# A change to a kernel

A Trainium2 kernel in raw Bass. Each change is traced through the code before it is run; then its result is given, and at the end why.

## The inputs

The reference program's inputs, by name, type and shape:

~~~text
x: float32 [4, 256, 128]
ctx_1024: float32 [4, 512, 128]
L0_attn_Wq: float32 [128, 128]
L0_attn_bq: float32 [128]
L0_attn_Wk: float32 [128, 128]
L0_attn_bk: float32 [128]
L0_attn_Wv: float32 [128, 128]
L0_attn_bv: float32 [128]
L0_attn_Wo: float32 [128, 128]
L0_attn_bo: float32 [128]
L0_xattn_Wq: float32 [128, 128]
L0_xattn_bq: float32 [128]
L0_xattn_Wk: float32 [128, 128]
L0_xattn_bk: float32 [128]
L0_xattn_Wv: float32 [128, 128]
L0_xattn_bv: float32 [128]
L0_ffn_Wr: float32 [8, 128]
L0_ffn_br: float32 [8]
L0_ffn_W1: float32 [8, 512, 128]
L0_ffn_b1: float32 [8, 512]
L0_ffn_W2: float32 [8, 128, 512]
L0_ffn_b2: float32 [8, 128]
~~~

## The kernel

This version passes the check below. Parts that the changes do not touch are left out, as marked.

~~~python
from contextlib import ExitStack
import concourse.bass as bass
from concourse import mybir
F32 = mybir.dt.float32
BF16 = mybir.dt.bfloat16
I32 = mybir.dt.int32
U32 = mybir.dt.uint32
ALU = mybir.AluOpType
ACT = mybir.ActivationFunctionType
AX = mybir.AxisListType
P = 128
B, S, D = 4, 256, 128
NT = S // P
TILES = B * NT
H = 16
DK = D // H
SK = 512
KT = SK // P
E, FF = 8, 512
FC = FF // P
PARTS = 3
PAIRS = PARTS * PARTS * DK
VW = 32
EPS = 1e-5
DECAY = 0.25
REGION = B * S + P
ROWS = E * REGION + P
LATE = S // P + 1
XW = D + 4
NOBODY = 1 << 20
FT = (B * S - E) // P + E
FT_OFTEN = FT - 2
EBITS, EWORD = 3, 8
RBITS, RWORD = 7, 3
FTE = -(-FT // EWORD) * EWORD
FTR = -(-FT // RWORD) * RWORD
FTP = max(FTE, FTR)
assert E <= 1 << EBITS and ROWS // P <= 1 << RBITS
WBUF = 6
ZBUF = 4
ONES2 = 0x3F803F80
TCOLS = S + 2 * E
SHUT = -1e30
CEIL = 1e30
UNITS = [(0, 0, 4), (0, 4, 4), (1, 0, 8), (0, 8, 4), (0, 12, 4), (1, 8, 8)]
NU = len(UNITS)
KBUF = 3
EBUF = 7
START = [("proj", 0, 0), ("proj", 1, 0), ("rouse", 0, 8), ("max", 0, 0), ("max", 0, 1), ("max", 0, 2),
         ("max", 0, 3), ("shift", 0, 0), ("max", 0, 4), ("max", 0, 5), ("shift", 0, 1)]
ROUND = [("pv", -1, 2), ("max", 1, 0), ("pv", -1, 3), ("evac", -1, 0), ("max", 1, 1), ("x2t", -2, 0),
         ("max", 1, 2), ("turn", -1, 0), ("exp", 0, 0), ("exp", 0, 1), ("back", -1, 0), ("out", -1, 0),
         ("exp", 0, 2), ("norm1", -1, 0), ("proj", 2, 0), ("route", -2, 0), ("exp", 0, 3), ("exp", 0, 4),
         ("x1t", -1, 0), ("exp", 0, 5), ("max", 1, 3), ("q2", -1, 0), ("pv", 0, 0), ("relu", -1, 0),
         ("pv", 0, 1), ("rank", -2, 0), ("shift", 1, 0), ("max", 1, 4), ("max", 1, 5), ("cross", -1, 0),
         ("ctx", 0, 0), ("shift", 1, 1), ("norm2", -1, 0)]
CHAIN = [("pv", -1, 2), ("pv", -1, 3), ("evac", -1, 0), ("turn", -1, 0), ("back", -1, 0), ("out", -1, 0),
         ("x2t", -2, 0), ("warm", -1, 8), ("norm1", -1, 0), ("route", -2, 0), ("x1t", -1, 0),
         ("warm", -1, 2), ("q2", -1, 0), ("rank", -2, 0), ("warm", -1, 1), ("relu", -1, 0), ("cross", -1, 0),
         ("warm", -1, 6), ("norm2", -1, 0), ("x2t", -1, 0), ("warm", -1, 2), ("route", -1, 0),
         ("rank", -1, 0), ("warm", -1, 18)]
def schedule():
    out = list(START)
    for r in range(B):
        out += [(kind, r + rel, u) for kind, rel, u in ROUND if 0 <= r + rel < B and (r > 0 or rel >= 0)]
    return out + [(kind, B + rel, u) for kind, rel, u in CHAIN]
def expert_schedule(first, past):
    out = [("gather", first, 0)]
    for i in range(first, past + 1):
        out += [("gather", i + 1, 0), ("up", i, 0), ("down", i - 1, 0)]
    return [p for p in out if first <= p[1] < past]
USES = {"proj": "mmm", "ctx": "mm", "max": "s", "shift": "m", "exp": "s", "back": "m", "out": "m",
        "x1t": "m", "q2": "m", "relu": "s", "cross": "m", "x2t": "m", "route": "m", "rank": "m",
        "gather": "m", "up": "s", "down": "m"}
def slots(order):
    at = {"s": 0, "m": 0}
    out = {}
    for piece in order:
        for j, ring in enumerate(USES.get(piece[0], "")):
            out[(*piece, j)] = (at[ring] % 2, at[ring] // 2)
            at[ring] += 1
    return out
def decoder_kernel(nc, xtok, xT, ctxT, wts, cols, rows, w1T, w2T, b1c, b2r, tables, out):
    order = schedule()
    spans = [(0, FT_OFTEN), (FT_OFTEN, FT)]
    place = slots(order + expert_schedule(*spans[0]) + expert_schedule(*spans[1]))
    norm_at = {p: n + 1 for n, p in enumerate(q for q in order if q[0] in ("out", "cross"))}
    norms = len(norm_at)
    WQ, WK, WV, WO, XQ, XK, XV, WR = range(8)
    BQ, BK, XBQ, XBK, BV = range(5)
    BO, XBV, BR = range(3)
    parts_dram = nc.dram_tensor("parts_dram", [B, 2, PARTS, DK, H, S], BF16, kind="Internal").ap()
    sorted_dram = nc.dram_tensor("sorted_dram", [ROWS, XW], F32, kind="Internal").ap()
    with ExitStack() as ctx:
        def sb(name, shape, dt=F32):
            return ctx.enter_context(nc.sbuf_tensor(name, shape, dt))
        def psum(name, cols_):
            return ctx.enter_context(nc.psum_tensor(name, [P, cols_], F32))
        def sem(name):
            return ctx.enter_context(nc.semaphore(name))
        w_sb = sb("w_sb", [P, 7 * D + E])
        cols_sb = sb("cols_sb", [P, 5])
        rows_sb = sb("rows_sb", [P, 2 * D + E])
        xT_sb = sb("xT_sb", [P, B * S])
        x_sb = sb("x_sb", [P, TILES, D])
        ctxT_sb = sb("ctxT_sb", [P, B * SK])
# ... lines 107 to 110 left out
        def W(i):
            return w_sb[:, i * D:(i + 1) * D] if i < WR else w_sb[:, WR * D:WR * D + E]
        def R(i):
            return rows_sb[:, i * D:(i + 1) * D] if i < BR else rows_sb[:, BR * D:BR * D + E]
        ident = sb("ident", [P, P])
        identb = sb("identb", [P, P], BF16)
        maskb = sb("maskb", [P, 4, P], BF16)
        before = sb("before", [P, P], BF16)
        onesb = sb("onesb", [P, P], BF16)
        blank = sb("blank", [P, XW])
        mhalf = sb("mhalf", [P, NT])
        ones = sb("ones", [2, S], BF16)
        decay = tab_sb[:, 0:S]
        rank8 = tab_sb[:, S:S + E]
        region = tab_sb[:, S + E:S + 2 * E]
        fills = tab_sb[0:1, S + 2 * E:S + 3 * E]
        lower = tab_sb[0:1, S + 3 * E:S + 3 * E + E * E].rearrange("p (a b) -> p a b", a=E)
        number = tab_sb[0:1, S + 3 * E + E * E:S + 3 * E + E * E + FTP * E].rearrange("p (i e) -> p i e", e=E)
        eplace = tab_sb[0:1, NTAB - 2 * FTP:NTAB - FTP]
        rplace = tab_sb[0:1, NTAB - FTP:NTAB]
        rest = sb("rest", [P, 2, S])
        parts = sb("parts", [P, 2, 2, PARTS, S], BF16)
        qx = sb("qx", [P, B, H, S], BF16)
        kx = sb("kx", [P, B, H, S], BF16)
        vx = sb("vx", [P, KBUF, NT, H, VW])
        mx = sb("mx", [P, 2, H, NT])
# ... lines 137 to 185 left out
        xres = [room[:, at + k * D:at + (k + 1) * D] for k in range(2)]
        token_room = qx[:, :, :, :].rearrange("p b h t -> p (b h t)").bitcast(F32)
        xt = [token_room[:, i * XW:(i + 1) * XW] for i in range(FT)]
        yo = [token_room[:, FT * XW + i * D:FT * XW + (i + 1) * D] for i in range(FT)]
# ... lines 190 to 195 left out
        ps_m = [psum(f"ps_m{i}", 512) for i in range(2)]
        ps_o = psum("ps_o", 1024)
        s_full = [sem(f"s_full{i}") for i in range(2)]
        s_free = [sem(f"s_free{i}") for i in range(2)]
        m_full = [sem(f"m_full{i}") for i in range(2)]
        m_free = [sem(f"m_free{i}") for i in range(2)]
        ring = {"s": (ps_s, s_full, s_free), "m": (ps_m, m_full, m_free)}
        ld_w = sem("ld_w")
        ld_rows = sem("ld_rows")
        ld_qk = sem("ld_qk")
        ld_x0 = sem("ld_x0")
        ld_cols = sem("ld_cols")
        ld_wv = sem("ld_wv")
        ld_xT = sem("ld_xT")
        ld_x = sem("ld_x")
        ld_ctx = [sem(f"ld_ctx{i}") for i in range(2)]
        ld_ffn = sem("ld_ffn")
        stored = [[sem(f"stored{b}_{w}") for w in range(2)] for b in range(B)]
        spread = [[sem(f"spread{b}_{half}") for half in range(2 if b == 0 else 1)] for b in range(B)]
        shifted = [[sem(f"shifted{b}_{u}") for u in range(2)] for b in range(B)]
        pool_done = sem("pool_done")
        consts = sem("consts")
        ones_ready = sem("ones_ready")
        ones_rows = sem("ones_rows")
        residual_ready = sem("residual_ready")
        dve = sem("dve")
        var_ready = sem("var_ready")
        rstd_ready = sem("rstd_ready")
        vx_ready = sem("vx_ready")
        first_part = sem("first_part")
        parts_ready = sem("parts_ready")
        mhi_ready = sem("mhi_ready")
# ... lines 228 to 250 left out
        def filled(eng, name, piece, j=0):
            slot, n = place[(*piece, j)]
            eng.wait_ge(ring[name][1][slot], n + 1)
            return ring[name][0][slot], ring[name][2][slot]
        def taken(eng, name, piece, j=0):
            slot, n = place[(*piece, j)]
            eng.wait_ge(ring[name][2][slot], n + 1)
        def vacant(pe, name, piece, j=0):
            slot, n = place[(*piece, j)]
            if n:
                pe.wait_ge(ring[name][2][slot], n)
            return ring[name][0][slot], ring[name][1][slot]
        def word_values(eng, words, k, bits, per_word, top):
            word = eng.value_load(words[0:1, k:k + 1], min_val=0, max_val=(1 << bits * per_word) - 1)
            return [((word >> bits * i) & ((1 << bits) - 1)).with_bounds(min_val=0, max_val=top)
                    for i in range(per_word)]
        def tile_experts(eng):
            return [e for k in range(FTE // EWORD) for e in word_values(eng, eword32, k, EBITS, EWORD, E - 1)]
        def tile_count(eng):
            return eng.value_load(ntiles32[0:1, 0:1], min_val=0, max_val=FT)
        @block.sync
        def _(sp):
            sp.dma_start(w_sb[:, 0:2 * D], wts[:, 0:2 * D]).then_inc(ld_qk, 16)
            sp.dma_start(w_sb[:, 2 * D:3 * D], wts[:, 2 * D:3 * D]).then_inc(ld_wv, 16)
            sp.dma_start(xT_sb[:, S:2 * S], xT[:, S:2 * S]).then_inc(ld_xT, 16)
            sp.wait_ge(ones_ready, 1)
            sp.dma_start(kx[PAIRS:PAIRS + 2, :, :, :].rearrange("o b h t -> o (b h) t"),
                         ones[:, :].unsqueeze(1).to_broadcast([2, B * H, S])).then_inc(ones_rows, 16)
            span = B * SK // 2
            for piece in order:
                kind, b, u = piece
                if kind == "proj":
                    def store(w, i):
                        sp.dma_start(parts_dram[b, w, i].rearrange("d h t -> h d t"), parts[:, b % 2, w, i, :])\
                            .then_inc(stored[b][w], 16)
                    for w in range(2):
                        sp.wait_ge(first_part, 2 * b + w + 1)
                        store(w, 0)
                    for w in range(2):
                        for i in range(1, PARTS):
                            sp.wait_ge(parts_ready, 4 * b + 2 * w + i)
                            store(w, i)
                    for part in range(2 if b == 0 else 1):
                        n = H // 2 if b == 0 else H
                        heads = slice(part * n, (part + 1) * n)
                        q_rows, k_rows = [parts_dram[b, w, :, :, heads, :].rearrange("i d h t -> i d (h t)") for w in range(2)]
                        sp.wait_ge(stored[b][0], 16 * PARTS)
                        for c in range(PARTS):
                            sp.dma_start(qx[c * PARTS * DK:(c + 1) * PARTS * DK, b, heads, :],
                                         q_rows[c].unsqueeze(0).to_broadcast([PARTS, DK, n * S])).then_inc(spread[b][part], 16)
                        sp.wait_ge(stored[b][1], 16 * PARTS)
                        sp.dma_start(kx[0:PAIRS, b, heads, :], k_rows.rearrange("i d n -> (i d) n").unsqueeze(0)
                                     .to_broadcast([PARTS, PARTS * DK, n * S])).then_inc(spread[b][part], 16)
                    if b == 0:
                        sp.dma_start(tab_sb[:, 0:TCOLS], tables[:, 0:TCOLS]).then_inc(ld_tab, 16)
                        sp.dma_start(tab_sb[0:1, TCOLS:], tables[0:1, TCOLS:]).then_inc(ld_tab, 16)
                        sp.dma_start(xT_sb[:, 2 * S:], xT[:, 2 * S:]).then_inc(ld_xT, 16)
                    if b == 1:
                        sp.dma_start(w_sb[:, 3 * D:], wts[:, 3 * D:]).then_inc(ld_w, 16)
                        sp.dma_start(ctxT_sb[:, 0:span], ctxT[:, 0:span]).then_inc(ld_ctx[0], 16)
                        sp.dma_start(x_sb[:, :, :], xtok.rearrange("(n p) d -> p n d", p=P)).then_inc(ld_x, 16)
                    if b == 2:
                        sp.dma_start(b1_sb[:, :], b1c).then_inc(ld_ffn, 16)
                        sp.wait_ge(blank_ready, 1)
                        sp.dma_start(sorted_dram[E * REGION:, :], blank[:, :]).then_inc(blanked, 16)
                        sp.dma_start(ctxT_sb[:, span:], ctxT[:, span:]).then_inc(ld_ctx[1], 16)
                        sp.dma_start(b2_sb[:, :, :].rearrange("p e d -> p (e d)"), b2r.partition_broadcast(P))\
                            .then_inc(ld_b2, 16)
                if kind == "max" and 0 <= NU * (b - 1) + u < E:
                    e = NU * (b - 1) + u
                    filled(sp, "s", piece)
                    sp.dma_start(w2_sb[:, e, :, :].rearrange("p c d -> p (c d)"), w2T[:, e * FC * D:(e + 1) * FC * D])\
                        .then_inc(ld_ffn, 16)
                if kind == "rank" and b == B - 2:
                    sp.wait_ge(ends_ready, 1)
                    for e in range(E):
                        row = sp.value_load(end32[0:1, e:e + 1], min_val=0, max_val=(E - 1) * REGION + (B - 1) * S)
                        sp.dma_start(sorted_dram[bass.ds(row, LATE * P), :].rearrange("(n p) w -> p n w", p=P),
                                     blank[:, :].unsqueeze(1).to_broadcast([P, LATE, XW])).then_inc(blanked, 16)
                if kind == "shift":
                    taken(sp, "m", piece)
                    heads = slice(u * H // 2, (u + 1) * H // 2)
                    for i in range(2):
                        sp.dma_start(qx[PAIRS + i:PAIRS + i + 1, b, heads, :].rearrange("o h (t q) -> o (h t) q", t=NT),
                                     mshift[:, b % 2, u, i, :]).then_inc(shifted[b][u], 16)
            sp.wait_ge(table_ready, 1)
            experts, blocks = [], []
            def load_w1(i):
                if i == len(experts):
                    experts.extend(word_values(sp, eword32, i // EWORD, EBITS, EWORD, E - 1))
                if i >= WBUF:
                    filled(sp, "s", ("up", i - WBUF, 0))
                sp.dma_start(w1_t[i % WBUF].rearrange("p (a f) -> p a f", a=1),
                             w1T.rearrange("p (e f) -> p e f", e=E)[:, bass.ds(experts[i], 1), :])\
                             .then_inc(w1_full[i % WBUF], 16)
            def load_tokens(i):
                if i == len(blocks):
                    blocks.extend(word_values(sp, rword32, i // RWORD, RBITS, RWORD, E * REGION // P))
                if i == 0:
                    sp.wait_ge(placed, 16 * TILES)
                sp.dma_start(xt[i], sorted_dram[bass.ds(blocks[i] * P, P), :]).then_inc(xt_full[i], 16)
            for i in range(2):
                load_w1(i)
            sp.wait_ge(table_ready, 2)
            for i in range(FT_OFTEN):
                load_tokens(i)
                if i + 2 < FT_OFTEN:
                    load_w1(i + 2)
            with sp.If(tile_count(sp) > FT_OFTEN):
                for i in range(FT_OFTEN, FT):
                    load_w1(i)
                    load_tokens(i)
        @block.gpsimd
        def _(pool):
            pool.dma_start(cols_sb[:, :], cols).then_inc(ld_cols, 16)
            signals = {}
            def own(ins, signal=pool_done):
                signals[signal.name] = signals.get(signal.name, 0) + 1
                ins.then_inc(signal, 1)
                pool.wait_ge(signal, signals[signal.name])
            own(pool.memset(ident[:, :], 0.0))
            own(pool.memset(maskb[:, :, :], 0.0))
            own(pool.affine_select(out=ident[:, :], in_=ident[:, :], compare_op=ALU.not_equal, fill=1.0, base=0,
                                   pattern=[[-1, P]], channel_multiplier=1))
            own(pool.affine_select(out=maskb[:, :, :], in_=maskb[:, :, :], compare_op=ALU.is_ge, fill=SHUT, base=0,
                                   pattern=[[0, 4], [-1, P]], channel_multiplier=1))
            own(pool.tensor_copy(identb[:, :], ident[:, :]), consts)
            pool.dma_start(rows_sb[:, :], rows.partition_broadcast(P)).then_inc(ld_rows, 16)
            own(pool.memset(blank[:, :], 0.0))
            own(pool.memset(blank[:, D:D + 1].bitcast(I32), NOBODY), blank_ready)
            own(pool.memset(mhalf[:, :], -0.5))
            own(pool.memset(x2[:, :, D:XW], 0.0))
            own(pool.iota(x2[:, :, D].bitcast(I32), pattern=[[P, TILES]], base=0, channel_multiplier=1))
            own(pool.memset(onesb[:, :], 1.0))
            own(pool.affine_select(out=before[:, :], in_=onesb[:, :], compare_op=ALU.is_gt, fill=0.0, base=0,
                                   pattern=[[1, P]], channel_multiplier=-1))
            pool.wait_ge(ld_tab, 32)
            own(pool.tensor_copy(regionb[:, :], region[0:1, :]), consts)
            pool.wait_ge(ld_x, 16)
            pool.wait_ge(ld_rows, 16)
            own(pool.tensor_tensor(x_sb[:, :, :], x_sb[:, :, :],
                                   R(BO).unsqueeze(1).to_broadcast([P, TILES, D]), ALU.add), residual_ready)
            for kind, b, u in order:
                if kind in ("out", "cross"):
                    pool.wait_ge(var_ready, norm_at[(kind, b, u)])
                    k = 0 if kind == "out" else 1
                    own(pool.tensor_tensor(rstd[:, k, :], var[:, k, :], mhalf[:, 0:NT], ALU.pow), rstd_ready)
                if kind == "rank":
                    if b == B - 1:
                        pool.wait_ge(blanked, 16 * (E + 1))
                    pool.wait_ge(ranked, b + 1)
                    for n in range(b * NT, (b + 1) * NT):
                        pool.indirect_dma_start(out=sorted_dram, out_offset=bass.IndirectOffsetOnAxis(ap=slot32[:, n:n + 1], axis=0),
                                                in_=x2[:, n, :], in_offset=None).then_inc(placed, 16)
            def write_tile(i):
                pool.wait_ge(yo_ready, i + 1)
                pool.indirect_dma_start(out=out, out_offset=bass.IndirectOffsetOnAxis(
                    ap=xt[i][:, D:D + 1].bitcast(I32), axis=0), in_=yo[i], in_offset=None,
                    bounds_check=B * S - 1, oob_is_err=False).then_inc(done, 16)
            def write_tiles(first, past):
                for i in range(first, past):
                    write_tile(i)
                pool.wait_ge(done, 16 * past)
            pool.wait_ge(table_ready, 1)
            count = tile_count(pool)
            write_tiles(*spans[0])
            with pool.If(count > FT_OFTEN):
                write_tiles(*spans[1])
        @block.scalar
        def _(act):
            act.dma_start(xT_sb[:, 0:S], xT[:, 0:S]).then_inc(ld_x0, 16)
            act.wait_ge(ld_cols, 16)
            for piece in order:
                kind, b, u = piece
                if kind == "proj":
                    if b >= 2:
                        for w in range(2):
                            act.wait_ge(stored[b - 2][w], 16 * PARTS)
                    for w in range(2):
                        y, _f = filled(act, "m", piece, w)
                        act.activation(parts[:, b % 2, w, 0, :], y[:, 0:S], ACT.Identity,
                                       bias=cols_sb[:, BQ + w:BQ + w + 1]).then_inc(first_part, 1)
                    vp, free = filled(act, "m", piece, 2)
                    act.wait_ge(vx_ready, 1)
                    if b >= KBUF:
                        act.wait_ge(pv_done, 4 * (b - KBUF + 1))
                    act.activation(vx[:, b % KBUF, :, :, 0:DK].rearrange("p t h d -> p (t h) d"),
                                   vp[:, 0:NT * D].rearrange("p (t h d) -> p (t h) d", t=NT, h=H), ACT.Copy)\
                                   .then_inc(free, 1)
                if kind == "ctx":
                    k2, free = filled(act, "m", piece, 0)
                    if b >= KBUF:
                        filled(act, "s", ("relu", b - KBUF, 0))
                    act.activation(k2T[:, b % KBUF, :], k2[:, :], ACT.Identity, bias=cols_sb[:, XBK:XBK + 1])\
                        .then_inc(free, 1)
                if kind == "shift":
# ... lines 447 to 450 left out
                if kind == "exp":
                    sc, free = filled(act, "s", piece)
                    k = NU * b + u
                    if k >= EBUF:
                        ob, ou = divmod(k - EBUF, NU)
                        act.wait_ge(pv_done, 4 * ob + (2 if ou < 3 else 4))
                    act.activation(es[:, k % EBUF, :], sc[:, :], ACT.Exp, scale=float(DK) ** -0.5).then_inc(free, 1)
                if kind == "evac":
                    act.wait_ge(pv_done, 4 * b + 4)
# ... lines 460 to 464 left out
                if kind == "back":
                    at, free = filled(act, "m", piece)
                    act.activation(attnT[:, :], at[:, 0:S], ACT.Identity, bias=cols_sb[:, BV:BV + 1]).then_inc(free, 1)
                if kind == "x1t":
                    at, free = filled(act, "m", piece)
                    act.activation(x1T[:, :], at[:, 0:S], ACT.Copy).then_inc(free, 1)
                if kind == "q2":
                    at, free = filled(act, "m", piece)
                    act.activation(q2T[:, :], at[:, 0:S], ACT.Identity, bias=cols_sb[:, XBQ:XBQ + 1]).then_inc(free, 1)
                if kind == "relu":
                    at, free = filled(act, "s", piece)
# ... lines 476 to 484 left out
            def deviation(i):
                act.wait_ge(vart_ready, i + 1)
                act.activation(devt[:, i % ZBUF:i % ZBUF + 1], vart[:, i % ZBUF:i % ZBUF + 1], ACT.Sqrt)\
                    .then_inc(devt_ready, 1)
            def tiles(first, past):
                for piece in expert_schedule(first, past):
                    kind, i, _u = piece
                    if kind == "gather" and i - 3 >= first:
                        deviation(i - 3)
                    if kind == "gather":
# ... lines 495 to 498 left out
                    if kind == "up":
# ... lines 500 to 502 left out
                        for c in range(FC):
                            ins = act.activation(hT[i % 2][:, c * P:(c + 1) * P], at[:, c * P:(c + 1) * P], ACT.Relu,
                                                 bias=b1_sb[:, bass.ds(experts[i] * FC + c, 1)])
                        ins.then_inc(free, 1)
                for i in range(past - 3, past):
                    if i >= first:
                        deviation(i)
            tiles(*spans[0])
            with act.If(count > FT_OFTEN):
                tiles(*spans[1])
        @block.tensor
        def _(pe):
            pe.wait_ge(ld_x0, 16)
            pe.wait_ge(ld_qk, 16)
            def keep_warm(times):
                for _i in range(times):
                    pe.matmul(ps_o[:, 0:512], identb[:, :], maskb[:, :, :], start=True, stop=True)
            for piece in order:
                kind, b, u = piece
                if kind == "proj":
                    if b:
                        pe.wait_ge(ld_xT, 16 if b == 1 else 32)
                    xTb = xT_sb[:, b * S:(b + 1) * S]
                    for w in (WQ, WK):
                        y, full = vacant(pe, "m", piece, w)
                        pe.matmul(y[:, 0:S], W(w), xTb, start=True, stop=True).then_inc(full, 1)
                    if b == 0:
                        pe.wait_ge(ld_wv, 16)
                    v, full = vacant(pe, "m", piece, 2)
                    for t in range(NT):
                        mm = pe.matmul(v[:, t * D:(t + 1) * D], xTb[:, t * P:(t + 1) * P], W(WV), start=True, stop=True)
                    mm.then_inc(full, 1)
                if kind == "ctx":
                    pe.wait_ge(ld_ctx[2 * b // B], 16)
                    pe.wait_ge(ld_w, 16)
                    cT = ctxT_sb[:, b * SK:(b + 1) * SK]
                    k2, full = vacant(pe, "m", piece, 0)
                    pe.matmul(k2[:, :], W(XK), cT, start=True, stop=True).then_inc(full, 1)
                    v, full = vacant(pe, "m", piece, 1)
                    for t in range(KT):
                        mm = pe.matmul(v[:, t * D:(t + 1) * D], cT[:, t * P:(t + 1) * P], W(XV), start=True, stop=True)
                    mm.then_inc(full, 1)
                if kind == "rouse":
                    pe.wait_ge(consts, 1)
                    keep_warm(u)
                if kind == "max":
                    if u == 0 or b == 0 and u == NU // 2:
                        pe.wait_ge(spread[b][u // (NU // 2) if b == 0 else 0], 16 * (PARTS + 1))
                    sc, full = vacant(pe, "s", piece)
                    t, h0, _n = max_unit(u)
                    keys = (t + 1) * P
                    hs = 512 // keys
                    for bank in range(2):
                        o = sc[:, bank * 512:(bank + 1) * 512].rearrange("p (h k) -> p h k", h=hs)
                        pe.matmul(o[:, :, t * P:keys], identb[:, :], maskb[:, 0:hs, :], start=True, stop=False,
                                  skip_group_check=True)
                        for j in range(hs):
                            h = h0 + bank * hs + j
                            mm = pe.matmul(o[:, j, :], qx[0:PAIRS, b, h, t * P:(t + 1) * P], kx[0:PAIRS, b, h, 0:keys],
                                           start=False, stop=(j == hs - 1), skip_group_check=True)
                    mm.then_inc(full, 1)
                if kind == "warm":
                    pe.wait_ge(attn_ready, B)
                    keep_warm(u)
                if kind == "shift":
                    for last in (NU // 2 * (u + 1) - 2, NU // 2 * (u + 1) - 1):
                        taken(pe, "s", ("max", b, last))
                    mt, full = vacant(pe, "m", piece)
                    pe.transpose(mt[0:H, 0:P], mx[:, b % 2, u * H // 2:(u + 1) * H // 2, :].rearrange("p h t -> p (h t)"),
                                 ident[:, :]).then_inc(full, 1)
                if kind == "exp":
                    if u % (NU // 2) == 0:
                        pe.wait_ge(shifted[b][u // (NU // 2)], 32)
                        if b == 0 and u == 0:
                            pe.wait_ge(ones_rows, 16)
                    sc, full = vacant(pe, "s", piece)
                    kt, h0, n = UNITS[u]
                    qs = S - kt * P
                    for j in range(n):
                        h = h0 + j
                        mm = pe.matmul(sc[:, j * qs:(j + 1) * qs], kx[0:PAIRS + 2, b, h, kt * P:(kt + 1) * P],
                                       qx[0:PAIRS + 2, b, h, kt * P:S], start=True, stop=True)
                    mm.then_inc(full, 1)
                if kind == "pv":
                    pe.wait_ge(p_ready, NU * b + (3 if u < 2 else 6))
                    if u == 0:
                        taken(pe, "m", ("proj", b, 0), 2)
                        if b:
                            pe.wait_ge(attn_ready, b)
                    for kt in range(NT):
                        for j in range(4):
# ... lines 594 to 596 left out
                            mm = pe.matmul(ps_o[VW * j:VW * (j + 1), u * S + kt * P:(u + 1) * S], vx[:, b % KBUF, kt, h, :],
                                           es[:, (NU * b + k) % EBUF, at:at + qs], start=(kt == 0), stop=(kt == 1))
                    mm.then_inc(pv_done, 1)
                if kind == "turn":
# ... lines 601 to 612 left out
                if kind == "out":
                    taken(pe, "m", ("back", b, 0))
                    y, full = vacant(pe, "m", piece)
                    for t in range(NT):
                        mm = pe.matmul(y[:, t * D:(t + 1) * D], attnT[:, t * P:(t + 1) * P], W(WO), start=True, stop=True)
                    mm.then_inc(full, 1)
                if kind == "x1t":
# ... lines 620 to 624 left out
                if kind == "q2":
                    taken(pe, "m", ("x1t", b, 0))
                    at, full = vacant(pe, "m", piece)
                    pe.matmul(at[:, 0:S], W(XQ), x1T[:, :], start=True, stop=True).then_inc(full, 1)
                if kind == "relu":
                    taken(pe, "m", ("q2", b, 0))
                    taken(pe, "m", ("ctx", b, 0))
                    at, full = vacant(pe, "s", piece)
                    for k in range(KT):
                        mm = pe.matmul(at[:, k * S:(k + 1) * S], k2T[:, b % KBUF, k * P:(k + 1) * P], q2T[:, :],
                                       start=True, stop=True)
                    mm.then_inc(full, 1)
                if kind == "cross":
# ... lines 638 to 651 left out
                if kind == "route":
                    taken(pe, "m", ("x2t", b, 0))
                    at, full = vacant(pe, "m", piece)
                    for t in range(NT):
                        mm = pe.matmul(at[:, t * E:(t + 1) * E], x2T[:, t * P:(t + 1) * P], W(WR),
                                       start=True, stop=True)
                    mm.then_inc(full, 1)
                if kind == "rank":
# ... lines 660 to 663 left out
                    for t in range(NT + 1):
                        n = b * NT + t
                        o = at[:, t * E:(t + 1) * E]
                        if t < NT:
                            pe.matmul(o, onesb[0:1, :], regionb[0:1, :], start=True, stop=False)
                            pe.matmul(o, before[:, :], hotb[:, n, :], start=False, stop=(n == 0))
                        for m in range(n):
                            mm = pe.matmul(o, onesb[:, :], hotb[:, m, :], start=(m == 0 and t == NT), stop=(m == n - 1))
                    mm.then_inc(full, 1)
            pe.wait_ge(ld_ffn, 16 * (E + 1))
# ... lines 674 to 677 left out
            def tiles(first, past):
                for piece in expert_schedule(first, past):
# ... lines 680 to 684 left out
                    if kind == "up":
# ... lines 686 to 688 left out
                        for c in range(FC):
                            mm = pe.matmul(at[:, c * P:(c + 1) * P], w1_t[i % WBUF][:, c * P:(c + 1) * P], xsT[i % 2],
                                           start=True, stop=True)
                        mm.then_inc(full, 1)
                    if kind == "down":
# ... lines 694 to 704 left out
        def _(v):
            link = [0]
            def mark(ins):
                link[0] += 1
                ins.then_inc(dve, 1)
                return link[0]
            def own(ins):
                v.wait_ge(dve, mark(ins))
            def variance(k):
                for t in range(NT):
                    ins = v.bn_stats(stats[:, t, :], z[k][:, t, :])
                own(ins)
                for t in range(NT):
                    ins = v.bn_aggr(mv[:, k, t, :], stats[:, t, :])
                own(ins)
                v.tensor_scalar(var[:, k, :], mv[:, k, :, 1], EPS, None, ALU.add).then_inc(var_ready, 1)
            def normalise(k, dst, ready):
                for t in range(NT):
                    ins = v.tensor_scalar(dst[:, t, :], z[k][:, t, :], mv[:, k, t, 0:1], rstd[:, k, t:t + 1],
                                          ALU.subtract, ALU.mult)
                ins.then_inc(ready, 1)
            v.memset(ones[:, :].bitcast(U32), ONES2).then_inc(ones_ready, 1)
            v.memset(vx[:, :, :, :, :].rearrange("p b t h w -> p (b t h) w")[:, :, DK + 1:VW], 0.0)
            v.memset(vx[:, :, :, :, :].rearrange("p b t h w -> p (b t h) w")[:, :, DK:DK + 1], 1.0)\
                .then_inc(vx_ready, 1)
            for piece in order:
                kind, b, u = piece
                if kind == "proj":
                    if b == 0:
                        v.wait_ge(ld_cols, 16)
                    if b >= 2:
                        for w in range(2):
                            v.wait_ge(stored[b - 2][w], 16 * PARTS)
                    for w in range(2):
                        p = [parts[:, b % 2, w, i, :] for i in range(PARTS)]
                        y, free = filled(v, "m", piece, w)
                        v.wait_ge(first_part, 2 * b + w + 1)
                        v.scalar_tensor_tensor(out=rest[:, w, :], in0=y[:, 0:S], scalar=cols_sb[:, BQ + w:BQ + w + 1],
                                               in1=p[0], op0=ALU.add, op1=ALU.subtract).then_inc(free, 1)
                        taken(v, "m", piece, w)
                        v.tensor_copy(p[1], rest[:, w, :]).then_inc(parts_ready, 1)
                        v.wait_ge(parts_ready, 4 * b + 2 * w + 1)
                        v.tensor_tensor(p[2], rest[:, w, :], p[1], ALU.subtract).then_inc(parts_ready, 1)
                if kind == "ctx":
                    vp, free = filled(v, "m", piece, 1)
                    v.wait_ge(ld_rows, 16)
                    if b >= KBUF:
                        filled(v, "m", ("cross", b - KBUF, 0))
                    v.tensor_tensor(v2[:, b % KBUF, :, :], vp[:, :].rearrange("p (k d) -> p k d", k=KT),
                                    R(XBV).unsqueeze(1).to_broadcast([P, KT, D]), ALU.add).then_inc(free, 1)
                if kind == "max":
                    sc, free = filled(v, "s", piece)
                    t, h0, n = max_unit(u)
                    if u == 0 and b >= 2:
                        filled(v, "m", ("shift", b - 2, 1))
                    v.tensor_reduce(mx[:, b % 2, h0:h0 + n, t], sc[:, :].rearrange("p (h k) -> p h k", h=n), AX.X,
# ... lines 761 to 767 left out
                if kind == "exp":
# ... lines 769 to 771 left out
                    qs = S - kt * P
                    e = es[:, (NU * b + u) % EBUF, :].rearrange("p (h q) -> p h q", h=nh)
                    v.scalar_tensor_tensor(out=e, in0=e, scalar=CEIL, in1=decay[:, 0:qs].unsqueeze(1).to_broadcast([P, nh, qs]),
                                           op0=ALU.min, op1=ALU.mult).then_inc(p_ready, 1)
                if kind == "turn":
# ... lines 777 to 780 left out
                    for t in range(NT):
                        ins = v.reciprocal(rden[:, t, :], o[:, t, :, DK])
                    own(ins)
                    for t in range(NT):
                        ins = v.tensor_tensor(attn[:, t, :].rearrange("p (h d) -> p h d", h=H), o[:, t, :, 0:DK],
                                              rden[:, t, :].unsqueeze(2).to_broadcast([P, H, DK]), ALU.mult)
                        if t == 0:
                            own(ins)
# ... lines 789 to 815 left out
                if kind == "route":
# ... lines 817 to 819 left out
                    v.tensor_tensor(lg[:, :, :], at[:, 0:NT * E].rearrange("p (t e) -> p t e", t=NT),
                                    R(BR).unsqueeze(1).to_broadcast([P, NT, E]), ALU.add).then_inc(free, 1)
                    taken(v, "m", piece)
                    own(v.tensor_reduce(lgmax[:, :], lg[:, :, :], AX.X, ALU.max))
# ... lines 824 to 828 left out
                    v.tensor_tensor(hotb[:, b * NT:(b + 1) * NT, :], hot[:, :, :],
                                    lgmax[:, :].unsqueeze(2).to_broadcast([P, NT, E]), ALU.is_equal)\
                                    .then_inc(hot_ready, 1)
                if kind == "rank":
# ... lines 833 to 841 left out
            taken(v, "m", ("rank", B - 1, 0))
            own(v.tensor_tensor(more[:, :, :], total[:, :].unsqueeze(2).to_broadcast([1, E, E]),
                                fills.unsqueeze(1).to_broadcast([1, E, E]), ALU.is_gt))
            own(v.tensor_reduce(ntile[:, :], more[:, :, :], AX.X, ALU.add))
            own(v.tensor_tensor(more[:, :, :], lower, ntile[:, :].unsqueeze(1).to_broadcast([1, E, E]), ALU.mult))
            own(v.tensor_reduce(ends[:, :], more[:, :, :], AX.X, ALU.add))
            own(v.tensor_tensor(past[:, :, :], ends[:, :].unsqueeze(1).to_broadcast([1, FTP, E]), number, ALU.is_le))
            own(v.tensor_reduce(texp[:, :], past[:, :, :], AX.X, ALU.add))
            own(v.tensor_tensor(past2[:, :, :], past[:, :, :], ntile[:, :].unsqueeze(1).to_broadcast([1, FTP, E]), ALU.mult))
            own(v.tensor_reduce(tfirst[:, :], past2[:, :, :], AX.X, ALU.add))
            own(v.scalar_tensor_tensor(out=past[:, :, 0], in0=texp[:, :], scalar=E - 1.0, in1=eplace,
# ... lines 853 to 866 left out
            def residual(i):
                v.wait_ge(xt_full[i], 16)
                return v.tensor_tensor(xres[i % 2], xt[i][:, 0:D],
                                       b2_sb[:, bass.ds(experts[i], 1), :].rearrange("p a d -> p (a d)"), ALU.add)
            def normalise_tile(i):
                k = i % ZBUF
                v.wait_ge(devt_ready, i + 1)
                own(v.reciprocal(rstdt[:, k:k + 1], devt[:, k:k + 1]))
                v.tensor_scalar(yo[i], zt[k], mvt[:, k, 0:1], rstdt[:, k:k + 1], ALU.subtract, ALU.mult)\
                    .then_inc(yo_ready, 1)
# ... lines 877 to 898 left out
NTAB = S + 3 * E + E * E + FTP * E + 2 * FTP
def shape_tables(np):
    late = np.arange(S)[None, :] - np.arange(P)[:, None]
    decay = np.where(late >= 0, np.maximum(late, 1).astype(np.float64) ** -DECAY, 0.0)
    e = np.arange(E)
    flat = [E - e, REGION * e, P * e, (e[None, :] <= e[:, None]).ravel(), np.repeat(np.arange(FTP), E),
            1 << EBITS * (np.arange(FTP) % EWORD), 1 << RBITS * (np.arange(FTP) % RWORD)]
    flat = np.concatenate(flat)
    return np.concatenate([decay, np.broadcast_to(flat, (P, flat.size))], axis=1).astype(np.float32)
def max_unit(u):
    half, k = divmod(u, NU // 2)
    return (0, 8 * half, 8) if k == 0 else (1, 8 * half + 4 * (k - 1), 4)
def where(kt, h):
    for k, (t, h0, n) in enumerate(UNITS):
        if t == kt and h0 <= h < h0 + n:
            return k, (h - h0) * (S - kt * P)
def kernel(**inputs):
# ... lines 916 to 935 left out
    for name, v in arrays.items():
        arrays[name] = np.ascontiguousarray(v)
        args.append(nc.dram_tensor(name, v.shape, mybir.dt.from_np(v.dtype), kind="ExternalInput").ap())
    args.append(nc.dram_tensor("out", (B * S, D), F32, kind="ExternalOutput").ap())
# ... lines 940 to 943 left out
~~~

## The check

Each version is built for the chip and then run in the instruction-level simulator with its race detector on. The run must end, and the outputs must be finite and agree with the reference within bounds. A version can fail by a data race, a semaphore race, a deadlock, NaN or inf, wrong values, a read of memory that it has not written, or a refusal by the build. The simulator fills memory that was never written with NaN and refuses most reads of bytes that still belong to an earlier tile.

## Change 1, to the kernel above

~~~diff
--- before.py
+++ after.py
@@ -45,6 +45,7 @@
 UNITS = [(0, 0, 4), (0, 4, 4), (1, 0, 8), (0, 8, 4), (0, 12, 4), (1, 8, 8)]
 NU = len(UNITS)
 KBUF = 3
+SPREADS = 2 * PARTS * PARTS
 EBUF = 7
 START = [("proj", 0, 0), ("proj", 1, 0), ("rouse", 0, 8), ("max", 0, 0), ("max", 0, 1), ("max", 0, 2),
          ("max", 0, 3), ("shift", 0, 0), ("max", 0, 4), ("max", 0, 5), ("shift", 0, 1)]
@@ -89,7 +90,6 @@
     WQ, WK, WV, WO, XQ, XK, XV, WR = range(8)
     BQ, BK, XBQ, XBK, BV = range(5)
     BO, XBV, BR = range(3)
-    parts_dram = nc.dram_tensor("parts_dram", [B, 2, PARTS, DK, H, S], BF16, kind="Internal").ap()
     sorted_dram = nc.dram_tensor("sorted_dram", [ROWS, XW], F32, kind="Internal").ap()
     with ExitStack() as ctx:
         def sb(name, shape, dt=F32):
@@ -210,8 +210,7 @@
         ld_x = sem("ld_x")
         ld_ctx = [sem(f"ld_ctx{i}") for i in range(2)]
         ld_ffn = sem("ld_ffn")
-        stored = [[sem(f"stored{b}_{w}") for w in range(2)] for b in range(B)]
-        spread = [[sem(f"spread{b}_{half}") for half in range(2 if b == 0 else 1)] for b in range(B)]
+        spread = [sem(f"spread{b}") for b in range(B)]
         shifted = [[sem(f"shifted{b}_{u}") for u in range(2)] for b in range(B)]
         pool_done = sem("pool_done")
         consts = sem("consts")
@@ -280,27 +279,17 @@
             for piece in order:
                 kind, b, u = piece
                 if kind == "proj":
-                    def store(w, i):
-                        sp.dma_start(parts_dram[b, w, i].rearrange("d h t -> h d t"), parts[:, b % 2, w, i, :])\
-                            .then_inc(stored[b][w], 16)
+                    def spread_part(w, i):
+                        for k in range(PARTS):
+                            row = (PARTS * i + k if w == 0 else PARTS * k + i) * DK
+                            sp.dma_start((qx, kx)[w][row:row + DK, b, :, :], parts[:, b % 2, w, i, :]).then_inc(spread[b], 16)
                     for w in range(2):
                         sp.wait_ge(first_part, 2 * b + w + 1)
-                        store(w, 0)
+                        spread_part(w, 0)
                     for w in range(2):
                         for i in range(1, PARTS):
                             sp.wait_ge(parts_ready, 4 * b + 2 * w + i)
-                            store(w, i)
-                    for part in range(2 if b == 0 else 1):
-                        n = H // 2 if b == 0 else H
-                        heads = slice(part * n, (part + 1) * n)
-                        q_rows, k_rows = [parts_dram[b, w, :, :, heads, :].rearrange("i d h t -> i d (h t)") for w in range(2)]
-                        sp.wait_ge(stored[b][0], 16 * PARTS)
-                        for c in range(PARTS):
-                            sp.dma_start(qx[c * PARTS * DK:(c + 1) * PARTS * DK, b, heads, :],
-                                         q_rows[c].unsqueeze(0).to_broadcast([PARTS, DK, n * S])).then_inc(spread[b][part], 16)
-                        sp.wait_ge(stored[b][1], 16 * PARTS)
-                        sp.dma_start(kx[0:PAIRS, b, heads, :], k_rows.rearrange("i d n -> (i d) n").unsqueeze(0)
-                                     .to_broadcast([PARTS, PARTS * DK, n * S])).then_inc(spread[b][part], 16)
+                            spread_part(w, i)
                     if b == 0:
                         sp.dma_start(tab_sb[:, 0:TCOLS], tables[:, 0:TCOLS]).then_inc(ld_tab, 16)
                         sp.dma_start(tab_sb[0:1, TCOLS:], tables[0:1, TCOLS:]).then_inc(ld_tab, 16)
@@ -424,8 +413,7 @@
                 kind, b, u = piece
                 if kind == "proj":
                     if b >= 2:
-                        for w in range(2):
-                            act.wait_ge(stored[b - 2][w], 16 * PARTS)
+                        act.wait_ge(spread[b - 2], 16 * SPREADS)
                     for w in range(2):
                         y, _f = filled(act, "m", piece, w)
                         act.activation(parts[:, b % 2, w, 0, :], y[:, 0:S], ACT.Identity,
@@ -546,8 +534,8 @@
                     pe.wait_ge(consts, 1)
                     keep_warm(u)
                 if kind == "max":
-                    if u == 0 or b == 0 and u == NU // 2:
-                        pe.wait_ge(spread[b][u // (NU // 2) if b == 0 else 0], 16 * (PARTS + 1))
+                    if u == 0:
+                        pe.wait_ge(spread[b], 16 * SPREADS)
                     sc, full = vacant(pe, "s", piece)
                     t, h0, _n = max_unit(u)
                     keys = (t + 1) * P
@@ -733,8 +721,7 @@
                     if b == 0:
                         v.wait_ge(ld_cols, 16)
                     if b >= 2:
-                        for w in range(2):
-                            v.wait_ge(stored[b - 2][w], 16 * PARTS)
+                        v.wait_ge(spread[b - 2], 16 * SPREADS)
                     for w in range(2):
                         p = [parts[:, b % 2, w, i, :] for i in range(PARTS)]
                         y, free = filled(v, "m", piece, w)
~~~

### Trace

1. The hunks, in order.
 - Constants: `SPREADS = 2 * PARTS * PARTS` is 18.
 - DRAM: the tensor `parts_dram` is removed.
 - Semaphores: `stored[b][w]` goes. `spread[b][half]` becomes a single `spread[b]`.
 - SP, `proj`: the stores to DRAM and the broadcast loads from it are replaced by `spread_part(w, i)`. This makes three DMAs per part from `parts[:, b % 2, w, i, :]` (SBUF) straight into `qx` or `kx` (SBUF), rows `row:row + DK`.
 - ACT, `proj`: reuse of `parts` now waits for `spread[b - 2]` at 288.
 - PE, `max`: a wait for `spread[b]` at 288, only at `u == 0`.
 - DVE, `proj`: the same reuse wait as ACT.

2. The constant and the counts. With PARTS = 3 and two values of w, `spread_part` runs once for i = 0 per w, then twice per w for i = 1 and 2, so six times. Each run makes three DMAs of +16. That gives 18 DMAs and 288 on `spread[b]`, which equals `16 * SPREADS`. All waits ask for the full total, so no partial sum from a mixture of completions can satisfy them. The semaphore is one per b and is never reused.

3. Row coverage. PAIRS is 9 * 8 = 72.
 - For w = 0, `row = (3 * i + k) * 8`. Part 0 goes to rows 0, 8, 16, part 1 to 24, 32, 40, part 2 to 48, 56, 64. The removed code put part c at `c * PARTS * DK` and repeated it three times, so the same blocks hold the same part.
 - For w = 1, `row = (3 * k + i) * 8`. Part 0 goes to 0, 24, 48, part 1 to 8, 32, 56, part 2 to 16, 40, 64. The removed code laid out (i d) in 24 rows and repeated them, which gives the same blocks.
 - Every one of the 72 rows is written for all 16 heads and 256 columns, so no byte read by `max` or `exp` is unwritten. Rows 72 and 73 still come from `mshift` and `ones`.

4. Do the sources exist when SP reads them? For i = 0 SP waits `first_part` at 2b + w + 1, raised by the ACT write of part 0 on completion. For i = 1 and 2 it waits `parts_ready` at 4b + 2w + i, raised by the DVE writes of `p[1]` and `p[2]`. With b = 0, w = 1, i = 2 the value is 4, the last of the four increments. In the middle, b = 2, w = 0, i = 1 waits for 9. At the end, b = 3, w = 1, i = 2 waits for 16. All close on the producer's own increment.

5. Is the reuse of `parts[:, b % 2]` still guarded? At b = 2 both ACT and DVE wait for `spread[0]` at 288 before writing. That covers all eighteen reads of the buffer, since the Trainium skill's page on DMA states that the full increment means the data has landed. The old `stored` waits go with the old reads of `parts`. No printed line still names `stored` or `parts_dram` after the diff.

6. Can PE start too early or wait for ever? `max` b = 0, u = 0 waits for 288, and the old second wait at u = 3 for the other half is covered because the whole of H is now on one semaphore. SP makes these DMAs in `proj` b = 0, before it meets any `shift` or later wait, and the parts they need come from ACT and DVE work on PE's `proj` 0, which PE issues before `max`. For `proj` 2, ACT and DVE wait for `spread[0]`, already required by the first `max`. No cycle appears. `exp` follows `shifted[b]`, which follows `max`, so its reads of the same rows are ordered too.

7. What does one DMA pair with what? The destination `(qx, kx)[w][row:row + DK, b, :, :]` has shape [8, 16, 256]: partition d first, then head h, then t. The source `parts[:, b % 2, w, i, :]` has shape [128, 256]. Both hold 32,768 elements, so the counts agree. The shapes differ in form, as the printed transfer of `mshift[:, b % 2, u, i, :]` into a [1, 16, 128] view does, so elements pair by flat order. Is a partition of `parts` numbered as h * DK + d or as d * H + h?

8. The removed store answers this. `parts_dram[b, w, i]` is [DK, H, S], and the view `.rearrange("d h t -> h d t")` is [16, 8, 256], walked with h slowest. It took `parts[:, ...]` with 128 partitions, so partition p landed at h = p // 8, d = p % 8. Hence p = h * 8 + d. The later read `"i d h t -> i d (h t)"` put d on the partition of `qx` and h in the free dimension. The DRAM round trip made the transposition of h and d.

9. The new transfer has no such rearrangement on either side. Destination row d, head h sits at flat block d * 16 + h, so it takes source partition d * 16 + h.
 - d = 0, h = 0: source 0, required 0.
 - d = 0, h = 1: source 1, required 8. Source 1 is head 0, component 1.
 - d = 1, h = 0: source 16, required 1. Source 16 is head 2, component 0.
 - d = 4, h = 3: source 67, required 28. Source 67 is head 8, component 3.
 - d = 7, h = 15: source 127, required 127.
 So head slot 0 collects partitions 0, 16, 32, ..., 112, which are component 0 of heads 0, 2, 4, ..., 14.

10. Could the same mixing of q and k cancel? A score sums over d within a slot. Slot h now gives the sum over d of q[16d + h] * k[16d + h], while the reference needs the sum over d of q[8h + d] * k[8h + d]. These are different sets of eight products, so a consistent permutation does not cancel. `vx` is still split `"p (t h d) -> p (t h) d"`, so the value heads keep h * 8 + d. The weights on the host are prepared in lines left out, but the diff changes none of them, and step 8 fixes the numbering that the passing code used.

11. Are the wrong scores finite? The inputs are all written. The row maxima in `mx` come from the same scores at the keys that `maskb` leaves open, and the subtraction through rows 72 and 73 uses them, so the exponentials of those keys stay near or below 1, with `CEIL` as a bound on the others. The denominators are therefore positive. The attention weights are simply those of other products, and the error passes through `out`, the normalisation and the expert routing.

12. Is the DMA itself accepted? The Trainium skill warns that an SBUF access pattern whose non-leading dim steps whole partitions mis-addresses. As written, each side keeps its partitions in dim 0: 8 for the destination, 128 for the source. How the builder balances the two is not printed. A refusal is possible, but the `mshift` transfer shows that SBUF to SBUF with unequal partition counts is taken.

13. Weighing. Counts, waits and coverage all close. The fault certain on every schedule is the missing exchange of h and d in `spread_part`: the heads are scrambled in `qx` and `kx` for every b. The version is expected to run to the end with finite but wrong outputs. A refusal by the build over the reshaped transfer ranks second.

Verdict before the run: it gives wrong values (chance of passing: 4 in 100).

### Result

The version failed with a semaphore race.

~~~text
SemaphoreRace: SP (I-83) increments semaphore 114:ld_xT from 16 to 32 and is not ordered after PE (I-1661)'s wait for it >= 16, which can be met by SP (I-54) (incremented it to 16) and also by this update: on hardware the wait may pass after either.
~~~

## Trying a fix

The message says that SP's second load, of `xT[:, 2 * S:]`, raises `ld_xT` from 16 to 32 without being ordered after either PE's wait for 16 at `proj` b = 1 or the first load's increment, so its early engine counts can meet that wait. The removed `stored` waits held SP until later DMAs of its queue had landed, and with them the first load. `spread_part` issues without waiting for any DMA, so removing those waits set the race off. SP is to see `ld_xT` at 16 before the second load. The fault of steps 7 to 10 stands behind it: flat pairing puts source partition 16d + h where 8h + d belongs. One transfer per head mends that, with partitions in dim 0 and `SPREADS` multiplied by `H`.

~~~diff
--- before.py
+++ after.py
@@ -46,5 +46,5 @@
 NU = len(UNITS)
 KBUF = 3
-SPREADS = 2 * PARTS * PARTS
+SPREADS = 2 * PARTS * PARTS * H
 EBUF = 7
 START = [("proj", 0, 0), ("proj", 1, 0), ("rouse", 0, 8), ("max", 0, 0), ("max", 0, 1), ("max", 0, 2),
@@ -283,5 +283,7 @@
                         for k in range(PARTS):
                             row = (PARTS * i + k if w == 0 else PARTS * k + i) * DK
-                            sp.dma_start((qx, kx)[w][row:row + DK, b, :, :], parts[:, b % 2, w, i, :]).then_inc(spread[b], 16)
+                            for h in range(H):
+                                sp.dma_start((qx, kx)[w][row:row + DK, b, h, :],
+                                             parts[h * DK:(h + 1) * DK, b % 2, w, i, :]).then_inc(spread[b], 16)
                     for w in range(2):
                         sp.wait_ge(first_part, 2 * b + w + 1)
@@ -294,4 +296,5 @@
                         sp.dma_start(tab_sb[:, 0:TCOLS], tables[:, 0:TCOLS]).then_inc(ld_tab, 16)
                         sp.dma_start(tab_sb[0:1, TCOLS:], tables[0:1, TCOLS:]).then_inc(ld_tab, 16)
+                        sp.wait_ge(ld_xT, 16)
                         sp.dma_start(xT_sb[:, 2 * S:], xT[:, 2 * S:]).then_inc(ld_xT, 16)
                     if b == 1:
~~~

The second load now follows the first one's full count, which is issued unconditionally before it, so the race closes and no cycle arises. Each head's eight source partitions meet eight destination rows, which restores 8h + d. A batch makes 288 transfers, so its semaphore ends at 4608, and PE, ACT and DVE wait for exactly that. The risks are a limit on that count or on the number of DMAs, and an ordering in left-out lines that the old waits carried. Chance of passing: 77 in 100.

The patched version passed the check.

The run confirms that the patched version passes; it was not run on a chip. SP's wait for `ld_xT` at 16 cures the race, since the second load's increments now follow all that PE's wait counts. The two `xT` loads can no longer be in flight together, as change 1 allowed. The message itself names only the missing order after PE's wait; that the second load was not ordered after the first load's increments either is read from the code. The per-head transfers keep the direct SBUF path but make 288 DMAs per b in place of 18. No run tested either hunk alone, so that the head exchange alone fails the check is not proven.

## Why change 1 failed

For a wait for at least a count, an increment that it did not count is safe when ordered after the wait or after the increments that it counted. Before the change the second kind of order likely held: the Trainium skill's DMA page says that a completion increment lands only after every earlier write of its engine, so full `stored` counts imply the first load's count.

A chip is exposed too (not run). The same page says that with two DMAs in flight on one semaphore, early engine completions of the later can fill the count, so `proj` 1 could read `xT_sb` bytes that have not landed.

The trace in hindsight. Step 5 went wrong: "The old `stored` waits go with the old reads of `parts`." It looked only at ACT and DVE. SP's own `stored` waits stood before `sp.dma_start(xT_sb[:, 2 * S:], xT[:, 2 * S:]).then_inc(ld_xT, 16)`. No step visited `ld_xT`, and step 6 asked about PE's waits without it. Listing what SP issues after the removed waits, then setting `ld_xT`'s 16 and 32 against PE's wait for b = 1, would have shown an increment ordered neither after that wait nor after the increments it counts. Step 13's "Counts, waits and coverage all close" is therefore false. So are its expectation that the version runs to the end and the verdict of wrong values.

The head exchange in steps 7 to 10 holds as arithmetic, but the failing run stopped before any value was compared. The patched version pairs each head's rows directly and its outputs agreed with the reference; no run had the exchange without the race.

To carry over. When a change removes a wait from a DMA-issuing queue, check every later DMA on that queue whose semaphore is shared with an earlier DMA: where some engine waits for the partial count, the later increment must be ordered after that wait or after the earlier increments, or each load needs its own semaphore.
